# A change to a kernel

A Trainium2 kernel in raw Bass. Each change is traced through the code before it is run; then its result is given, and at the end why.

## The inputs

From the reference program:

~~~python
kernel_name = 'mk_flamingo_gated_d2_seqx_r4_046ee8'
~~~

The reference program's inputs, by name, type and shape:

~~~text
x: float32 [8, 256, 512]
ctx_2048: float32 [8, 256, 512]
g_xattn: float32 [2]
g_ffn: float32 [2]
L0_xattn_wq: float32 [512, 2048]
L0_xattn_wk: float32 [512, 512]
L0_xattn_wv: float32 [512, 512]
L0_xattn_wo: float32 [2048, 512]
L0_xattn_wk_ctx: float32 [512, 512]
L0_xattn_wv_ctx: float32 [512, 512]
L0_xattn_q_norm_w: float32 [128]
L0_xattn_k_norm_w: float32 [128]
L0_ffn_w_gate: float32 [512, 2048]
L0_ffn_w_up: float32 [512, 2048]
L0_ffn_w_down: float32 [2048, 512]
L1_ffn_w1: float32 [2048, 512]
L1_ffn_b1: float32 [2048]
L1_ffn_w2: float32 [512, 2048]
L1_ffn_b2: float32 [512]
~~~

## The kernel

This version passes the check below. Parts that the changes do not touch are left out, as marked.

~~~python
from contextlib import ExitStack
import numpy as np
import concourse.bass as bass
from concourse import mybir
F32 = mybir.dt.float32
F32R = mybir.dt.float32r
BF16 = mybir.dt.bfloat16
I32 = mybir.dt.int32
ALU = mybir.AluOpType
ACT = mybir.ActivationFunctionType
AX_X = mybir.AxisListType.X
P = 128
B, L, D = 8, 256, 512
PAIRS = B // 2
# ... lines 15 to 17 left out
HQ, HKV, HD = 16, 4, 128
GROUP = HQ // HKV
# ... lines 20 to 26 left out
class Counter:
    def __init__(self, sem, per):
        self.sem = sem
        self.per = per
    def start(self, eng):
        eng.sem_inc(self.sem, self.per)
    def at(self, turn, n):
        assert -self.per < n <= self.per
        return self.sem, turn * self.per + (self.per + n)
def wait_apart(eng, steps, turn, n, passed):
    eng.wait_ge(*steps.at(turn, n))
    eng.sem_inc(passed, 1)
# ... lines 39 to 44 left out
def three_passes(pe, out, terms, start=True, stop=True):
    for k, (wh, wl, xh, xl) in enumerate(terms):
# ... lines 47 to 50 left out
class Alloc:
# ... lines 52 to 60 left out
    def counter(self, name, per):
        return Counter(self.sem(name), per)
# ... lines 63 to 92 left out
class LayerNorm:
    def __init__(self, mem, x_arrived, x, spread=1):
# ... lines 95 to 103 left out
        self.passed = mem.sem("ln_passed")
    def statistics(self, dve, turn):
        dve.wait_ge(*self.x_arrived.at(turn, self.x_arrived.per))
        for t in range(TT):
            dve.bn_stats(self.bn[:, t, :], self.x[:, t, :]).then_inc(self.stats.sem, 1)
        for t in range(TT):
            wait_apart(dve, self.stats, turn, TT, self.passed)
# ... lines 111 to 126 left out
def turns(eng, body):
    with eng.Fori(0, PAIRS - 1) as turn:
        body(turn, True)
    body(PAIRS - 1, False)
def tile_steps(eng, step):
    def steps(turn, before, first, last):
        for t in range(first, last):
# ... lines 134 to 139 left out
    with eng.Fori(1, PAIRS) as turn:
        steps(turn, turn - 1, 0, TT)
    steps(PAIRS - 1, None, TT, 2 * TT)
# ... lines 143 to 146 left out
def keys_values(nc, io, c, scr):
    with ExitStack() as ctx:
# ... lines 149 to 154 left out
        weights = WeightSplit(mem, [(io[n].rearrange("(k p) n -> p k n", p=P), whole, w_hi[i][:], w_lo[i][:])
                                    for i, n in enumerate(names)])
# ... lines 157 to 161 left out
        ss = [mem.sb(f"ss{i}", [P, HKV]) for i in range(2)]
        sv = [mem.sb(f"sv{i}", [P, HKV]) for i in range(2)]
        rk = [mem.sb(f"rk{i}", [P, HKV]) for i in range(2)]
# ... lines 165 to 168 left out
        kt = [mem.sb(f"kt{s}", [P, HKV, TOK]) for s in range(SRC)]
        v_hi = [mem.sb(f"v_hi{s}", [P, TT, HKV * HD], F32R) for s in range(SRC)]
        v_lo = [mem.sb(f"v_lo{s}", [P, TT, HKV * HD], F32R) for s in range(SRC)]
# ... lines 172 to 201 left out
        passed = mem.sem("passed")
# ... lines 203 to 211 left out
        def _(sp):
# ... lines 213 to 230 left out
            def body(turn, more):
                if more:
                    sp.wait_ge(*T_full.at(turn, DC))
                    load_cx(turn + 1)
                    sp.wait_ge(*ln.xn_ready.at(turn, TT))
                    load_x(turn + 1)
                sp.wait_ge(*lo_done.at(turn, NB))
                sp.dma_start(scr.xt_hi[turn], t_hi[0][:].bitcast(F32)).then_inc(xt_stored.sem, 16)
                sp.dma_start(scr.xt_lo[turn], t_lo[0][:].bitcast(F32)).then_inc(xt_stored.sem, 16)
                for n in (TT, 2 * TT):
                    s, _ = source(n - 1)
                    wait_apart(sp, kt_done, turn, n, passed)
                    sp.dma_start(scr.k[turn, s], kt[s][:]).then_inc(kv_stored[s].sem, 16)
                    wait_apart(sp, v_done, turn, n, passed)
                    sp.dma_start(scr.v_hi[turn, s], v_hi[s][:].bitcast(F32)).then_inc(kv_stored[s].sem, 16)
                    sp.dma_start(scr.v_lo[turn, s], v_lo[s][:].bitcast(F32)).then_inc(kv_stored[s].sem, 16)
            turns(sp, body)
            for s in (xt_stored, *kv_stored):
                sp.wait_ge(s.sem, s.per * (PAIRS + 1))
        @block.gpsimd
        def _(pool):
# ... lines 252 to 256 left out
            def body(turn, more):
                for i in range(NT):
                    pool.wait_ge(*k_sums.at(turn, 2 * i + 2))
                    pool.wait_ge(*kn_ready.at(turn, i - 1))
                    pool.tensor_tensor(rk[i % 2][:], sv[i % 2][:], c.minus_half[:, 0:HKV],
                                       ALU.pow).then_inc(k_rstd.sem, 1)
                    if more and i == 2:
                        ln.gpsimd(pool, turn + 1, c.minus_half)
            ln.gpsimd(pool, 0, c.minus_half)
            turns(pool, body)
        @block.tensor
        def _(pe):
# ... lines 269 to 278 left out
            def turn_keys(turn, i):
                pe.wait_ge(*kn_ready.at(turn, i + 1))
                pe.wait_ge(*kt_done.at(turn, i - 1))
                for h in range(HKV):
# ... lines 283 to 291 left out
            def body(turn, more):
                for i in range(NT):
                    s, t = source(i)
                    if t == 0:
                        pe.wait_ge(*lo_done.at(turn, DC * (i // TT + 1)))
                    beside = [(turn, DC + 2 * t), (turn, DC + 2 * t + 1)] if s == 1 else \
                        [(turn + 1, 2 * t), (turn + 1, 2 * t + 1)] if more else []
                    if t >= 2:
                        beside = []
                    product(turn, i, wk[s], K[i % 2], k_mul, K_full)
                    for at in beside[:1]:
                        turn_bank(*at)
                    product(turn, i, wv[s], V[i % 2], v_done, V_full)
                    for at in beside[1:]:
                        turn_bank(*at)
                    if i >= 1:
                        turn_keys(turn, i - 1)
                turn_keys(turn, NT - 1)
            for n in range(DC):
                turn_bank(0, n)
            turns(pe, body)
        @block.scalar
        def _(act):
# ... lines 315 to 324 left out
            def keep_keys(turn, i):
                s, t = source(i)
                act.wait_ge(*KT_full.at(turn, i + 1))
                act.activation(kt[s][:, :, t * P:(t + 1) * P], KT[i % 2][:].rearrange("p (h q) -> p h q", h=HKV),
                               ACT.Copy).then_inc(kt_done.sem, 1)
            def body(turn, more):
                for i in range(NT):
                    s, t = source(i)
                    act.wait_ge(*K_full.at(turn, i + 1))
                    act.wait_ge(*k_sums.at(turn, 2 * (i - 2) + 1))
                    act.activation(sq[i % 2][:], K[i % 2][:], ACT.Square).then_inc(sq_done.sem, 1)
                    if t < 2:
                        for n in (2 * t, 2 * t + 1):
                            if s == 1:
                                split_hi(turn, DC + n)
                            elif more:
                                split_hi(turn + 1, n)
                    act.wait_ge(*V_full.at(turn, i + 1))
                    if t == 0:
                        act.wait_ge(*kv_stored[s].at(turn, 0))
                    act.activation(v_hi[s][:, t, :], V[i % 2][:], ACT.Copy).then_inc(v_hi_done.sem, 1)
                    if i >= 1:
                        keep_keys(turn, i - 1)
                keep_keys(turn, NT - 1)
# ... lines 349 to 354 left out
            turns(act, body)
        @block.vector
        def _(dve):
# ... lines 358 to 378 left out
            def body(turn, more):
                for i in range(NT):
                    s, t = source(i)
                    bank, r = K[i % 2][:], i % 2
                    dve.wait_ge(*sq_done.at(turn, i + 1))
                    dve.tensor_reduce(ss[r][:], sq[r][:].rearrange("p (h d) -> p h d", h=HKV), AX_X,
                                      ALU.add).then_inc(k_sums.sem, 1)
                    dve.wait_ge(*k_sums.at(turn, 2 * i + 1))
                    dve.wait_ge(*k_rstd.at(turn, i - 1))
                    dve.tensor_scalar(sv[r][:], ss[r][:], 1.0 / HD, EPS_RMS, ALU.mult, ALU.add).then_inc(k_sums.sem, 1)
                    if s == 0:
                        dve.tensor_tensor(by_head(by_cos[:]), by_head(bank), over_heads(cosw[:, t % 2, :], HKV), ALU.mult)
                        dve.tensor_tensor(by_head(by_sin[:]), halves(bank),
                                          over_heads(sinw[:, t % 2, :], HKV)[:, :, ::-1, :],
                                          ALU.mult).then_inc(k_mul.sem, 1)
                        dve.wait_ge(*k_mul.at(turn, i + 1))
                        dve.tensor_tensor(rotated[:], by_cos[:], by_sin[:], ALU.add).then_inc(k_add.sem, 1)
                        dve.wait_ge(*k_add.at(turn, t + 1))
                        src = rotated
                    else:
                        dve.tensor_tensor(by_cos[:].rearrange("p (h d) -> p h d", h=HKV),
                                          bank.rearrange("p (h d) -> p h d", h=HKV),
                                          kw[:].rearrange("p (a d) -> p a d", a=1).to_broadcast([P, HKV, HD]),
                                          ALU.mult).then_inc(k_mul.sem, 1)
                        dve.wait_ge(*k_mul.at(turn, i + 1))
                        src = by_cos
                    dve.wait_ge(*k_rstd.at(turn, i + 1))
                    dve.wait_ge(*KT_full.at(turn, i - 1))
                    dve.tensor_tensor(kn[r][:].rearrange("p (h d) -> p h d", h=HKV),
                                      src[:].rearrange("p (h d) -> p h d", h=HKV),
                                      rk[r][:].rearrange("p (h a) -> p h a", a=1).to_broadcast([P, HKV, HD]),
                                      ALU.mult).then_inc(kn_ready.sem, 1)
                    dve.wait_ge(*v_hi_done.at(turn, i + 1))
                    dve.tensor_tensor(v_lo[s][:, t, :], V[i % 2][:], v_hi[s][:, t, :].bitcast(F32),
                                      ALU.subtract).then_inc(v_done.sem, 1)
                    if t < 2:
                        for n in (2 * t, 2 * t + 1):
                            if s == 1:
                                split_lo(turn, DC + n)
                            elif more:
                                split_lo(turn + 1, n)
                    if more and i == 2:
                        ln.statistics(dve, turn + 1)
                    if more and i == 3:
                        ln.normalise(dve, turn + 1, T_full.at(turn + 1, 0))
            turns(dve, body)
def attention(nc, io, c, scr):
    with ExitStack() as ctx:
        mem = Alloc(ctx, nc, "at_")
        wq_hi = mem.sb("wq_hi", [P, DC, HQ * HD], F32R)
        wq_lo = mem.sb("wq_lo", [P, DC, HQ * HD], F32R)
# ... lines 430 to 433 left out
        k_ctx = mem.sb("k_ctx", [P, HKV, TOK])
        k_tok = mem.sb("k_tok", [P, HKV, TOK])
        v_hi = [mem.sb(f"v_hi{s}", [P, TT, HKV * HD], F32R) for s in range(2)]
        v_lo = [mem.sb(f"v_lo{s}", [P, TT, HKV * HD], F32R) for s in range(2)]
# ... lines 438 to 443 left out
        UNITS = HKV * 2 * 2
        S_N = UNITS * GROUP
# ... lines 446 to 448 left out
        rsum = mem.sb("rsum", [P, S_N])
        prob = [mem.sb(f"prob{i}", [P, GROUP, 2 * L]) for i in range(2)]
        weights = WeightSplit(mem, [(wq[:, :, g * GW:(g + 1) * GW], whole, wq_hi[:, :, g * GW:(g + 1) * GW],
                                     wq_lo[:, :, g * GW:(g + 1) * GW]) for g in range(HKV)], raw=prob)
        pt_hi = [mem.sb(f"pt_hi{i}", [P, GROUP * P], F32R) for i in range(4)]
        pt_lo = [mem.sb(f"pt_lo{i}", [P, GROUP * P], F32R) for i in range(4)]
        ot = [mem.sb(f"ot{i}", [P, GROUP, L]) for i in range(2)]
        cosw = mem.sb("cosw", [P, L])
        sinw = mem.sb("sinw", [P, L])
        qw = mem.sb("qw", [P, 1])
        mask_f = mem.sb("mask_f", [P, P])
        mask = mem.sb("mask", [P, P], BF16)
        S = [mem.bank(f"S{i}") for i in range(2)]
        PT = [mem.bank(f"PT{i}") for i in range(2)]
        O = mem.bank("O")
        Q = mem.bank("Q")
        R = mem.bank("R")
        units = [(g, b, qb) for g in range(HKV) for b in range(2) for qb in range(2)]
        blocks = [2 + qb + 1 for g, b, qb in units]
        first = [sum(blocks[:u]) for u in range(UNITS)]
        T_N = sum(blocks)
        def ahead(turn, more, u):
            g, i = divmod(u, GROUP)
            if u < UNITS - GROUP:
                return [(turn, GROUP * (g + 1) + i)]
            return [(turn + 1, i)] if more and u < UNITS else []
        xt_arrived = mem.counter("xt_arrived", 32)
        kv_arrived = [mem.counter(f"kv_arrived{g}", 96) for g in range(HKV)]
        Q_full = mem.counter("Q_full", HQ)
        q_sq = mem.counter("q_sq", HQ)
        R_full = mem.counter("R_full", HQ)
        r_read = mem.counter("r_read", HKV)
        r_ready = mem.counter("r_ready", HKV)
        q_mul = mem.counter("q_mul", HQ)
        q_ready = mem.counter("q_ready", HQ)
        S_full = mem.counter("S_full", S_N)
        max_done = mem.counter("max_done", S_N)
        bias_done = mem.counter("bias_done", S_N)
        exp_done = mem.counter("exp_done", S_N)
        rsum_done = mem.counter("rsum_done", S_N // 2)
        normed = mem.counter("normed", S_N)
        PT_full = mem.counter("PT_full", T_N)
        pt_hi_done = mem.counter("pt_hi_done", T_N)
        pt_done = mem.counter("pt_done", T_N)
        PV_done = mem.counter("PV_done", T_N)
        o_done = mem.counter("o_done", UNITS)
        o_stored = [mem.counter(f"o_stored{i}", HKV * 32) for i in range(2)]
        setup = mem.sem("setup")
        passed = mem.sem("passed")
        tables = mem.sem("tables")
        ctx.callback(mem.end)
# ... lines 500 to 506 stand in the diff
            sp.dma_start(qw[:], io["L0_xattn_q_norm_w"].rearrange("(p a) -> p a", a=1)).then_inc(setup, 16)
            sp.dma_start(mask_f[:], io["c_diag_mask"]).then_inc(setup, 16)
            def load_xt(turn):
                sp.dma_start(xt_hi[:].bitcast(F32), scr.xt_hi[turn]).then_inc(xt_arrived.sem, 16)
                sp.dma_start(xt_lo[:].bitcast(F32), scr.xt_lo[turn]).then_inc(xt_arrived.sem, 16)
            weights.load(sp, 0)
            load_xt(0)
            weights.load(sp, 1)
            def load_kv(turn, g):
                own = slice(g * HD, (g + 1) * HD)
                for s, k in ((1, k_ctx), (0, k_tok)):
                    sp.dma_start(k[:, g, :], scr.k[turn, s, :, g, :]).then_inc(kv_arrived[g].sem, 16)
                    for v, dram in ((v_hi[s], scr.v_hi), (v_lo[s], scr.v_lo)):
                        sp.dma_start(v[:, :, own].bitcast(F32), dram[turn, s, :, :, own]).then_inc(kv_arrived[g].sem, 16)
            for n in range(2, HKV):
# ... lines 522 to 533 stand in the diff
                s.start(pool)
            def add(turn, i):
                g, h = divmod(i, GROUP)
                pool.wait_ge(*q_mul.at(turn, i + 1))
                if h == 0:
                    pool.wait_ge(*S_full.at(turn, 16 * (g - 1)))
                pool.tensor_tensor(qt[g % 2][:, h, :], by_cos[i % 2][:], by_sin[i % 2][:],
                                   ALU.add).then_inc(q_ready.sem, 1)
            def factors(turn, g):
                pool.wait_ge(*r_read.at(turn, g + 1))
                pool.wait_ge(*exp_done.at(turn, 16 * (g - 1)))
                pool.tensor_tensor(rq[g % 2][:], qv[:], c.minus_half[:, 0:GROUP * TT],
                                   ALU.pow).then_inc(r_ready.sem, 1)
            def norm(turn, u, h):
                s = GROUP * u + h
                n = blocks[u] * P
                wait_apart(pool, rsum_done, turn, s // 2 + 1, passed)
                pool.tensor_scalar(prob[u % 2][:, h, 0:n], prob[u % 2][:, h, 0:n], rsum[:, s:s + 1], 1.0,
                                   ALU.mult, ALU.mult).then_inc(normed.sem, 1)
            def body(turn, more):
                for u in range(UNITS):
                    for h in range(GROUP):
                        norm(turn, u, h)
                    for t, i in ahead(turn, more, u):
                        if i % GROUP == GROUP - 1:
                            factors(t, i // GROUP)
                        add(t, i)
            for i in range(GROUP):
                add(0, i)
            factors(0, 0)
            turns(pool, body)
        @block.tensor
        def _(pe):
            for s in (Q_full, R_full, S_full, PT_full, PV_done):
                s.start(pe)
            pe.wait_ge(tables, 3)
            def project(turn, i):
                g = i // GROUP
                if i == 0:
                    pe.wait_ge(*xt_arrived.at(turn, 32))
                pe.wait_ge(weights.ready, g + 1)
                pe.wait_ge(*q_mul.at(turn, i))
                pe.wait_ge(*q_sq.at(turn, i))
                own = slice(i * HD, (i + 1) * HD)
                three_passes(pe, Q[:], [(wq_hi[:, k, own], wq_lo[:, k, own], xt_hi[:, k, :], xt_lo[:, k, :])
                                        for k in range(DC)]).then_inc(Q_full.sem, 1)
            def square_sums(turn, i):
                g, h = divmod(i, GROUP)
                pe.wait_ge(*q_sq.at(turn, i + 1))
                if h == 0:
                    pe.wait_ge(*r_read.at(turn, g))
# ... lines 585 to 588 left out
            def scores(turn, u, h):
                g, b, qb = units[u]
                s = GROUP * u + h
                if h == 0 and u % GROUP == 0:
                    pe.wait_ge(*kv_arrived[g].at(turn, 96))
                if u % GROUP == 0:
                    pe.wait_ge(*q_ready.at(turn, GROUP * g + h + 1))
                pe.wait_ge(*exp_done.at(turn, s - 1))
                bank = S[s % 2]
                q = qt[g % 2][:, h, b * L + qb * P:b * L + (qb + 1) * P]
                pe.matmul(bank[:, 0:L], q, k_ctx[:, g, b * L:(b + 1) * L], start=True, stop=True)
                pe.matmul(bank[:, L:L + (qb + 1) * P], q, k_tok[:, g, b * L:b * L + (qb + 1) * P],
                          start=True, stop=False)
                pe.matmul(bank[:, L + qb * P:L + (qb + 1) * P], c.ident_bf[:], mask[:],
                          start=False, stop=True).then_inc(S_full.sem, 1)
            def turn_probs(turn, u, kb):
                e = first[u] + kb
                pe.wait_ge(*pt_done.at(turn, e - 1))
                for h in range(GROUP):
                    if kb == 0:
                        pe.wait_ge(*normed.at(turn, GROUP * u + h + 1))
                    last = pe.transpose(PT[e % 2][:, h * P:(h + 1) * P], prob[u % 2][:, h, kb * P:(kb + 1) * P],
                                        c.ident[:])
                last.then_inc(PT_full.sem, 1)
            def values(turn, u, kb):
                g, b, qb = units[u]
                e = first[u] + kb
                pe.wait_ge(*pt_done.at(turn, e + 1))
                if kb == 0:
                    pe.wait_ge(*o_done.at(turn, u))
                s, at = 1 if kb < 2 else 0, (slice(None), 2 * b + kb % 2, slice(g * HD, (g + 1) * HD))
                three_passes(pe, O[:], [(v_hi[s][at], v_lo[s][at], pt_hi[e % 4][:], pt_lo[e % 4][:])],
                             start=(kb == 0), stop=(kb == blocks[u] - 1)).then_inc(PV_done.sem, 1)
            def body(turn, more):
                for u in range(UNITS + 1):
                    if u < UNITS:
                        scores(turn, u, 0)
                        scores(turn, u, 1)
                    if u >= 2 and blocks[u - 2] == 4:
                        values(turn, u - 2, 2)
                    if u >= 1:
                        turn_probs(turn, u - 1, 0)
                    if u >= 2:
                        values(turn, u - 2, blocks[u - 2] - 1)
                    if u >= 1:
                        turn_probs(turn, u - 1, 1)
                    for at in ahead(turn, more, u):
                        project(*at)
                    for i in range(2):
                        if u < UNITS:
                            scores(turn, u, 2 + i)
                        if u >= 1:
                            values(turn, u - 1, i)
                    if u >= 1:
                        turn_probs(turn, u - 1, 2)
                    for at in ahead(turn, more, u):
                        square_sums(*at)
                    if u >= 1 and blocks[u - 1] == 4:
                        turn_probs(turn, u - 1, 3)
                for kb in range(2, blocks[UNITS - 1]):
                    values(turn, UNITS - 1, kb)
            for i in range(GROUP):
                project(0, i)
                if i >= 1:
                    square_sums(0, i - 1)
            square_sums(0, GROUP - 1)
# ... lines 655 to 661 stand in the diff
                act.wait_ge(*R_full.at(turn, i - 1))
                act.activation(sq[i % 2][:], Q[:], ACT.Square).then_inc(q_sq.sem, 1)
            def exps(turn, u, h):
                g, b, qb = units[u]
                s = GROUP * u + h
                n = blocks[u] * P
                col = h * TT + 2 * b + qb
                act.wait_ge(*bias_done.at(turn, s + 1))
                if h == 0:
                    act.wait_ge(*PT_full.at(turn, first[u - 1] if u else first[UNITS - 1] - T_N))
                act.activation(prob[u % 2][:, h, 0:n], S[s % 2][:, 0:n], ACT.Exp, bias=bias[:, s:s + 1],
                               scale=rq[g % 2][:, col:col + 1], accum_out=sums[:, s:s + 1]).then_inc(exp_done.sem, 1)
            def keep_probs(turn, u, kb):
                e = first[u] + kb
                act.wait_ge(*PT_full.at(turn, e + 1))
                act.wait_ge(*PV_done.at(turn, e - 3))
                act.activation(pt_hi[e % 4][:], PT[e % 2][:], ACT.Copy).then_inc(pt_hi_done.sem, 1)
            def keep_output(turn, u):
                g, b, qb = units[u]
                act.wait_ge(*PV_done.at(turn, first[u] + blocks[u]))
                if qb == 0:
# ... lines 683 to 693 stand in the diff
                        exps(turn, u, 0)
                        exps(turn, u, 1)
                    if u >= 2:
                        keep_output(turn, u - 2)
                    if u >= 1:
                        keep_probs(turn, u - 1, 0)
                        keep_probs(turn, u - 1, 1)
                    for at in ahead(turn, more, u):
                        square(*at)
                    if u < UNITS:
                        exps(turn, u, 2)
                        exps(turn, u, 3)
                    if u >= 1:
                        for kb in range(2, blocks[u - 1]):
                            keep_probs(turn, u - 1, kb)
                keep_output(turn, UNITS - 1)
            for i in range(GROUP):
                weights.split_hi(act, i)
# ... lines 712 to 719 stand in the diff
                s.start(dve)
            dve.wait_ge(setup, 4 * 16)
            dve.tensor_scalar(cosw[:], cosw[:], qw[:, 0:1], None, ALU.mult).then_inc(tables, 1)
            dve.tensor_scalar(sinw[:], sinw[:], qw[:, 0:1], None, ALU.mult).then_inc(tables, 1)
            dve.tensor_copy(mask[:], mask_f[:]).then_inc(tables, 1)
            dve.wait_ge(tables, 3)
            def rotate(turn, i):
                r = i % 2
                dve.wait_ge(*Q_full.at(turn, i + 1))
                dve.wait_ge(*q_sq.at(turn, i + 1))
                dve.wait_ge(*q_ready.at(turn, i - 1))
                for out, bank, tab in ((by_cos[r][:], Q[:], cosw[:]),
                                       (by_sin[r][0:64, :], Q[64:128, :], sinw[64:128, :]),
                                       (by_sin[r][64:128, :], Q[0:64, :], sinw[0:64, :])):
                    n = out.shape[0]
                    last = dve.tensor_tensor(out.rearrange("p (b l) -> p b l", b=2),
                                             bank.rearrange("p (b l) -> p b l", b=2),
                                             tab.rearrange("p (a l) -> p a l", a=1).to_broadcast([n, 2, L]), ALU.mult)
                last.then_inc(q_mul.sem, 1)
            def factors(turn, g):
                dve.wait_ge(*R_full.at(turn, GROUP * (g + 1)))
                dve.wait_ge(*r_ready.at(turn, g))
                dve.tensor_scalar(qv[:], R[:, 0:GROUP * TT], EPS_RMS * HD, None, ALU.add).then_inc(r_read.sem, 1)
            def maximum(turn, u, h):
                g, b, qb = units[u]
                s = GROUP * u + h
                col = h * TT + 2 * b + qb
                dve.wait_ge(*S_full.at(turn, s + 1))
                dve.tensor_reduce(nmax[:, s:s + 1], S[s % 2][:, 0:blocks[u] * P], AX_X, ALU.max,
                                  negate=True).then_inc(max_done.sem, 1)
                dve.wait_ge(*max_done.at(turn, s + 1))
                if s % 16 == 0:
                    dve.wait_ge(*r_ready.at(turn, g + 1))
                dve.tensor_tensor(bias[:, s:s + 1], nmax[:, s:s + 1], rq[g % 2][:, col:col + 1],
                                  ALU.mult).then_inc(bias_done.sem, 1)
            def over_sums(turn, s):
                dve.wait_ge(*exp_done.at(turn, s + 2))
                dve.reciprocal(rsum[:, s:s + 2], sums[:, s:s + 2]).then_inc(rsum_done.sem, 1)
            def split_probs(turn, u, kb):
                i = first[u] + kb
                dve.wait_ge(*pt_hi_done.at(turn, i + 1))
                dve.tensor_tensor(pt_lo[i % 4][:], PT[i % 2][:], pt_hi[i % 4][:].bitcast(F32),
                                  ALU.subtract).then_inc(pt_done.sem, 1)
            def body(turn, more):
                for u in range(UNITS + 1):
                    if u < UNITS:
                        maximum(turn, u, 0)
                        maximum(turn, u, 1)
                    if u >= 1:
                        split_probs(turn, u - 1, 0)
                        split_probs(turn, u - 1, 1)
                    if u < UNITS:
                        over_sums(turn, GROUP * u)
                        maximum(turn, u, 2)
                        maximum(turn, u, 3)
                    if u >= 1:
                        split_probs(turn, u - 1, 2)
                    if u < UNITS:
                        over_sums(turn, GROUP * u + 2)
                    if u >= 1 and blocks[u - 1] == 4:
                        split_probs(turn, u - 1, 3)
                    for t, i in ahead(turn, more, u):
                        if i % GROUP == GROUP - 1:
                            factors(t, i // GROUP)
                        rotate(t, i)
# ... lines 785 to 788 left out
            turns(dve, body)
def down(nc, io, c, scr, tag, w, gate, x_from, x_to):
    with ExitStack() as ctx:
# ... lines 792 to 813 left out
        def _(sp):
            for s in (*a_arrived, *x_arrived, *y_stored):
                s.start(sp)
            def load_a(turn, t):
                sp.dma_start(a[t][:], scr.wide[turn, t]).then_inc(a_arrived[t].sem, 16)
# ... lines 819 to 832 left out
            with sp.Fori(0, PAIRS - 1) as turn:
# ... lines 834 to 841 left out
            for t in range(TT):
                store_y(PAIRS - 1, t)
            for s in y_stored:
                sp.wait_ge(s.sem, 16 * (PAIRS + 1))
        @block.tensor
        def _(pe):
            Y_full.start(pe)
            with pe.Fori(0, PAIRS) as turn:
# ... lines 850 to 861 left out
        def _(act):
# ... lines 863 to 874 left out
            with act.Fori(1, PAIRS) as turn:
# ... lines 876 to 878 left out
        def _(dve):
# ... lines 880 to 901 left out
            with dve.Fori(1, PAIRS) as turn:
# ... lines 903 to 909 left out
            add(PAIRS - 1, TT - 1)
def gate_up(nc, io, c, scr):
    with ExitStack() as ctx:
# ... lines 913 to 950 left out
        def _(sp):
            for s in (x_arrived, *h_stored):
                s.start(sp)
            sp.dma_start(x[:], scr.x[0][0]).then_inc(x_arrived.sem, 16)
            weights.load_all(sp)
            def body(turn, more):
                if more:
                    sp.wait_ge(*ln.xn_ready.at(turn, TT))
                    sp.dma_start(x[:], scr.x[0][turn + 1]).then_inc(x_arrived.sem, 16)
                for q in range(NC):
                    sp.wait_ge(*sparse.at(turn, SP * (q + 1)))
                    for t in range(TT):
                        sp.dma_start(scr.wide[turn, t, :, 4 * q:4 * q + 4, :],
                                     h[q % 2][:, :, t * P:(t + 1) * P]).then_inc(h_stored[q % 2].sem, 16)
            turns(sp, body)
            for s in h_stored:
                sp.wait_ge(s.sem, 2 * 64 * (PAIRS + 1))
        @block.gpsimd
        def _(pool):
            ln.rstd_ready.start(pool)
            with pool.Fori(0, PAIRS) as turn:
                ln.gpsimd(pool, turn, c.minus_half)
        @block.tensor
        def _(pe):
# ... lines 975 to 982 left out
            def body(turn, more):
                for i in range(IC):
                    q, j = divmod(i, 4)
                    if more and i == IC - 1:
                        turn_xn(turn + 1)
                    for n, bank, freed, full in (("g", G[i % 2], silu_done, G_full), ("u", U[i % 2], h_done, U_full)):
                        pe.wait_ge(weights.ready, 2 * q + (1 if n == "g" else 2))
                        pe.wait_ge(*freed.at(turn, i - 1))
                        for k in range(DC):
                            if i == 0 and n == "g":
                                pe.wait_ge(*lo_done.at(turn, k + 1))
                            last = three_passes(pe, bank[:], [(w_hi[n][q][:, k, j, :], w_lo[n][q][:, k, j, :],
                                                               n_hi[:, k, :], n_lo[:, k, :])],
                                                start=(k == 0), stop=(k == DC - 1))
                        last.then_inc(full.sem, 1)
            turn_xn(0)
            turns(pe, body)
        @block.scalar
        def _(act):
# ... lines 1002 to 1012 left out
            def body(turn, more):
                for i in range(IC):
                    act.wait_ge(*G_full.at(turn, i + 1))
                    act.wait_ge(*h_done.at(turn, i - 1))
                    act.activation(silu[i % 2][:], G[i % 2][:], ACT.Silu).then_inc(silu_done.sem, 1)
                    if i % 4 == 0 and i >= 4:
                        sizes(turn, i // 4 - 1)
                if more:
                    split_n(turn + 1)
                sizes(turn, NC - 1)
# ... lines 1023 to 1028 left out
            turns(act, body)
        @block.vector
        def _(dve):
# ... lines 1032 to 1074 left out
            def body(turn, more):
                for i in range(IC):
                    q, j = divmod(i, 4)
                    product(turn, i)
                    if more and i == 4:
                        ln.statistics(dve, turn + 1)
                    if more and i == 8:
                        ln.normalise(dve, turn + 1, T_full.at(turn + 1, 0))
                    if q >= 1 and j >= 1:
                        choose(turn, q - 1, j - 1)
                if more:
                    split_n(turn + 1)
                for step in range(3):
                    choose(turn, NC - 1, step)
# ... lines 1089 to 1094 left out
            turns(dve, body)
def cross(nc, io, c, scr):
    with ExitStack() as ctx:
# ... lines 1098 to 1106 left out
        NU = TT * HP
# ... lines 1108 to 1110 left out
        ot = [mem.sb(f"ot{i}", [P, D]) for i in range(2)]
        o = [mem.sb(f"o{i}", [P, D]) for i in range(2)]
        y = mem.sb("y", [P, TT, D])
        after = mem.sb("after", [P, P], I32)
# ... lines 1115 to 1132 left out
        exp_done = mem.counter("exp_done", NU)
        PT_full = mem.counter("PT_full", NU)
        pt_done = mem.counter("pt_done", NU)
        PV_done = mem.counter("PV_done", NU)
# ... lines 1137 to 1139 left out
        o_done = mem.counter("o_done", TT)
# ... lines 1141 to 1144 left out
        passed = mem.sem("passed")
# ... lines 1146 to 1155 left out
        def _(sp):
# ... lines 1157 to 1159 left out
            with sp.Fori(0, PAIRS) as turn:
                sp.wait_ge(*PV_done.at(turn, 0))
                sp.dma_start(cx[:], io["ctx_2048"][turn]).then_inc(cx_arrived.sem, 16)
                sp.wait_ge(*y_done.at(turn, 0))
                sp.dma_start(x[:], scr.x[1][turn]).then_inc(x_arrived.sem, 16)
        @block.gpsimd
        def _(pool):
            ln.rstd_ready.start(pool)
            with pool.Fori(0, PAIRS) as turn:
                ln.gpsimd(pool, turn, c.minus_half)
        @block.tensor
        def _(pe):
            for s in (T_full, S_full, PT_full, PV_done, O_turned):
                s.start(pe)
            pe.wait_ge(masks, 4)
            with pe.Fori(0, PAIRS) as turn:
# ... lines 1176 to 1189 left out
                def scores(u):
                    b, hp, qb = place(u)
                    t = 2 * b + qb
                    pe.wait_ge(*exp_done.at(turn, u - 3))
                    n = (qb + 1) * P
# ... lines 1195 to 1198 left out
                def turn_probs(u):
                    pe.wait_ge(*exp_done.at(turn, u + 1))
# ... lines 1201 to 1210 left out
                def values(u):
                    b, hp, qb = place(u)
                    pe.wait_ge(*pt_done.at(turn, u + 1))
                    if hp == 0:
                        pe.wait_ge(*o_done.at(turn, 2 * b + qb - 1))
                    for a in range(2):
                        head = 2 * hp + a
                        rows = slice(head % 4 * HD1, (head % 4 + 1) * HD1)
                        for kb in range(2):
                            last = pe.matmul(O[qb][rows, head // 4 * P:(head // 4 + 1) * P],
                                             cx[:, 2 * b + kb, head * HD1:(head + 1) * HD1], pt[u % 2][:, 2 * a + kb, :],
                                             start=(kb == 0), stop=(kb == 1))
                    last.then_inc(PV_done.sem, 1)
                def turn_outputs(t):
                    pe.wait_ge(*ot_done.at(turn, t + 1))
                    for k in range(DC):
                        last = pe.transpose(O[t % 2][:, k * P:(k + 1) * P], ot[t % 2][:, k * P:(k + 1) * P], c.ident[:])
# ... lines 1228 to 1244 left out
        def _(act):
            for s in (hi_done, t_kept, exp_done, pt_done, ot_done, y_stored):
                s.start(act)
            with act.Fori(0, PAIRS) as turn:
# ... lines 1249 to 1271 left out
                def keep_probs(u):
                    act.wait_ge(*PT_full.at(turn, u + 1))
                    act.wait_ge(*PV_done.at(turn, u - 1))
                    act.activation(pt[u % 2][:].rearrange("p a q -> p (a q)"), PT[u % 2][:],
                                   ACT.Copy).then_inc(pt_done.sem, 1)
                def keep_outputs(t):
                    act.wait_ge(*PV_done.at(turn, 2 * HP * (t // 2 + 1) - 1 + t % 2))
                    act.wait_ge(*O_turned.at(turn, t - 1))
                    act.activation(ot[t % 2][:], O[t % 2][:], ACT.Copy).then_inc(ot_done.sem, 1)
                for u in range(NU + 3):
                    if u >= 3:
                        keep_probs(u - 3)
                    if u < NU:
                        b, hp, qb = place(u)
                        act.wait_ge(*max_done.at(turn, u + 1))
                        act.wait_ge(*PT_full.at(turn, u - 3))
                        for a in range(2):
                            head = 2 * hp + a
                            last = act.activation(prob[u % 4][:, a, :], S[u % 4][:, a * L:(a + 1) * L], ACT.Exp,
                                                  bias=nmax[:, u, a:a + 1], accum_out=sums[:, 2 * b + qb, head:head + 1])
                        last.then_inc(exp_done.sem, 1)
# ... lines 1293 to 1298 left out
                act.dma_start(scr.x[2][turn], y[:]).then_inc(y_stored.sem, 16)
            act.wait_ge(y_stored.sem, 16 * (PAIRS + 1))
        @block.vector
        def _(dve):
            for s in (lo_done, t_kept_dve, masked_done, max_done, rsum_done, o_done, y_done, ln.stats, ln.xn_ready):
# ... lines 1304 to 1310 left out
            with dve.Fori(0, PAIRS) as turn:
# ... lines 1312 to 1334 left out
                def maximum(u):
                    b, hp, qb = place(u)
                    bank = S[u % 4][:].rearrange("p (a l) -> p a l", a=2)
                    wait_apart(dve, S_full, turn, u + 1, passed)
                    dve.copy_predicated(bank[:, :, qb * P:(qb + 1) * P],
# ... lines 1340 to 1343 left out
                def finish(t):
                    dve.wait_ge(*exp_done.at(turn, 2 * HP * (t // 2 + 1) - 1 + t % 2))
# ... lines 1346 to 1348 left out
                    dve.tensor_tensor(o[t % 2][:].rearrange("p (h d) -> p h d", h=H1),
                                      O[t % 2][:].rearrange("p (h d) -> p h d", h=H1),
                                      rsum[:, t, :].rearrange("p (h a) -> p h a", a=1).to_broadcast([P, H1, HD1]),
                                      ALU.mult).then_inc(o_done.sem, 1)
                    if t == 0:
                        dve.wait_ge(*y_stored.at(turn, 0))
                    dve.wait_ge(*o_done.at(turn, t + 1))
# ... lines 1356 to 1364 left out
def quantised_ffn(nc, io, c, scr, out):
    with ExitStack() as ctx:
# ... lines 1367 to 1380 left out
        junk = [mem.sb(f"junk{i}", [P, n]) for i, n in enumerate((D, INNER))]
# ... lines 1382 to 1438 left out
        def _(sp):
# ... lines 1440 to 1450 left out
            with sp.Fori(0, PAIRS) as turn:
                for t in range(TT):
                    sp.wait_ge(*xb_done.at(turn, t + 1 - TT))
                    sp.dma_start(x[:, t, :], scr.x[2][turn, :, t, :]).then_inc(x_arrived[t].sem, 16)
# ... lines 1455 to 1524 left out
        def _(act):
# ... lines 1526 to 1597 left out
            for s in y_stored:
                act.wait_ge(s.sem, 16 * (PAIRS + 1))
# ... lines 1600 to 1695 left out
class Scratch:
    def __init__(self, nc, kind="Internal"):
        def dram(name, shape, dt=F32):
            return nc.dram_tensor(name, shape, dt, kind=kind).ap()
        self.xt_hi = dram("xt_hi", [PAIRS, P, DC, TOK])
        self.xt_lo = dram("xt_lo", [PAIRS, P, DC, TOK])
        self.k = dram("keys", [PAIRS, 2, P, HKV, TOK])
        self.v_hi = dram("values_hi", [PAIRS, 2, P, TT, HKV * HD])
        self.v_lo = dram("values_lo", [PAIRS, 2, P, TT, HKV * HD])
        self.wide = dram("wide", [PAIRS, TT, P, IC, P])
        self.x = [dram(f"x_after{i}", [PAIRS, P, TT, D]) for i in range(3)]
# ... lines 1707 to 1715 left out
    after = np.arange(L)[None, :] > np.arange(L)[:, None]
# ... lines 1717 to 1725 left out
def build(nc, io, out, stages=(1, 2, 3, 4, 5, 6, 7), kind="Internal"):
# ... lines 1727 to 1730 left out
    with ExitStack() as ctx:
        c = Consts(ctx, nc)
        scr = Scratch(nc, kind)
        if 1 in stages:
            keys_values(nc, io, c, scr)
        if 2 in stages:
            attention(nc, io, c, scr)
        if 3 in stages:
            down(nc, io, c, scr, "o_", io["L0_xattn_wo"].rearrange("(i c p) n -> i p c n", p=P, c=4), 0, io["x"], scr.x[0])
        if 4 in stages:
            gate_up(nc, io, c, scr)
        if 5 in stages:
            down(nc, io, c, scr, "d_", io["L0_ffn_w_down"].rearrange("(i q j) n -> i q j n", j=4, q=P), 2,
                 scr.x[0], scr.x[1])
        if 6 in stages:
            cross(nc, io, c, scr)
        if 7 in stages:
            quantised_ffn(nc, io, c, scr, out)
# ... lines 1749 to 1765 left out
~~~

## The check

Each version is built for the chip and then run in the instruction-level simulator with its race detector on. The run must end, and the outputs must be finite and agree with the reference within bounds. A version can fail by a data race, a semaphore race, a deadlock, NaN or inf, wrong values, a read of memory that it has not written, or a refusal by the build. The simulator fills memory that was never written with NaN and refuses most reads of bytes that still belong to an earlier tile.

## Change 1, to the kernel above

~~~diff
--- before.py
+++ after.py
@@ -500,7 +500,7 @@
         block = ctx.enter_context(nc.Block())
         @block.sync
         def _(sp):
-            for s in (xt_arrived, *kv_arrived):
+            for s in (xt_arrived, *kv_arrived, *o_stored):
                 s.start(sp)
             sp.dma_start(cosw[:], io["c_cos_head"]).then_inc(setup, 16)
             sp.dma_start(sinw[:], io["c_sin_head"]).then_inc(setup, 16)
@@ -522,12 +522,21 @@
                 weights.load(sp, n)
             for g in range(HKV):
                 load_kv(0, g)
-            with sp.Fori(0, PAIRS - 1) as turn:
-                sp.wait_ge(*Q_full.at(turn, HQ))
-                load_xt(turn + 1)
-                for g in range(HKV):
-                    sp.wait_ge(*PV_done.at(turn, first[4 * g + 3] + blocks[4 * g + 3]))
-                    load_kv(turn + 1, g)
+            def body(turn, more):
+                for u, (g, b, qb) in enumerate(units):
+                    if more and u == UNITS - GROUP - 1:
+                        sp.wait_ge(*Q_full.at(turn, HQ))
+                        load_xt(turn + 1)
+                    if qb == 1:
+                        wait_apart(sp, o_done, turn, u + 1, passed)
+                        for t in range(2):
+                            sp.dma_start(scr.wide[turn, 2 * b + t, :, GROUP * g:GROUP * (g + 1), :],
+                                         ot[b][:, :, t * P:(t + 1) * P]).then_inc(o_stored[b].sem, 16)
+                    if more and b == 1 and qb == 1:
+                        load_kv(turn + 1, g)
+            turns(sp, body)
+            for s in o_stored:
+                sp.wait_ge(s.sem, s.per * (PAIRS + 1))
         @block.gpsimd
         def _(pool):
             for s in (r_ready, q_ready, normed):
@@ -655,7 +664,7 @@
             turns(pe, body)
         @block.scalar
         def _(act):
-            for s in (q_sq, exp_done, pt_hi_done, o_done, *o_stored):
+            for s in (q_sq, exp_done, pt_hi_done, o_done):
                 s.start(act)
             def square(turn, i):
                 act.wait_ge(*Q_full.at(turn, i + 1))
@@ -683,11 +692,6 @@
                     act.wait_ge(*o_stored[b].at(turn, 32 * g))
                 act.activation(ot[b][:, :, qb * P:(qb + 1) * P], O[:].rearrange("p (h q) -> p h q", h=GROUP),
                                ACT.Copy).then_inc(o_done.sem, 1)
-                if qb == 1:
-                    act.wait_ge(*o_done.at(turn, u + 1))
-                    for t in range(2):
-                        act.dma_start(scr.wide[turn, 2 * b + t, :, GROUP * g:GROUP * (g + 1), :],
-                                      ot[b][:, :, t * P:(t + 1) * P]).then_inc(o_stored[b].sem, 16)
             def body(turn, more):
                 for u in range(UNITS + 1):
                     if u < UNITS:
@@ -712,8 +716,6 @@
                 square(0, i)
             act.wait_ge(weights.ready, HKV)
             turns(act, body)
-            for s in o_stored:
-                act.wait_ge(s.sem, s.per * (PAIRS + 1))
         @block.vector
         def _(dve):
             for s in (r_read, q_mul, max_done, bias_done, rsum_done, pt_done):
~~~

### Trace

1. The hunks in order.
 - `sp` start list: adds `*o_stored`, so the base 128 of both counters now comes from `sp`.
 - `sp` loop: `Fori` over 3 turns becomes `turns(sp, body)`. It walks 16 units, reloads `xt_hi`/`xt_lo` at u = 11, stores `ot[b]` to `scr.wide` at qb = 1, and reloads `k_ctx`, `k_tok`, `v_hi`, `v_lo` at b = qb = 1. It ends with waits on `o_stored`. The reload's wait on `PV_done` is gone.
 - `act` start list: loses `*o_stored`.
 - `keep_output`: loses the wait on `o_done` and two DMAs.
 - End of `act`: loses the final `o_stored` waits.

2. Counter bases. `o_stored` has per = `HKV * 32` = 128. `sp` adds 128 once. `act` waits `o_stored[b].at(turn, 32 * g)` in the printed tail of the qb = 0 branch: for turn 0, g = 0 this is 128, met by the start alone. Could a DMA increment meet it instead? The first store into `o_stored[b]` needs `o_done` for unit (0, b, 1), which `act` produces after passing that wait. The start is therefore the only source. The base is added exactly once, since the same hunk set removes it from `act`.

3. Store waits. `wait_apart(sp, o_done, turn, u + 1, passed)` with per 16: turn 0, u = 1 gives 18; turn 1, u = 7 gives 16 + 16 + 8 = 40; turn 3, u = 15 gives 48 + 32 = 80. `act` raises `o_done` once per unit in order, from 16, so 18 means units 0 and 1 both written. The DMA reads `ot[b][:, :, t*P:(t+1)*P]` for t = 0 and 1; t = 0 is the qb = 0 half, t = 1 the qb = 1 half. Both activations complete before the count is reached, because each increment hangs on its activation. The wait removed from `act` served only this DMA's read, and `sp` now makes the same wait.

4. Reuse of `ot[b]`. For g = 1, b = 0, turn 0, `act` waits 128 + 32 = 160. The group 0 stores contribute 16 each, 32 in all. The Trainium skill's DMA page warns that two DMAs in flight on one semaphore can let a smaller threshold pass early. Here the threshold is the full sum of everything issued: the next store on that semaphore needs `o_done` of unit 5, which lies behind this wait. For turn 1, g = 0 the value is 256 = 128 + 4·32, again the full sum. The qb = 1 write follows its qb = 0 write on `act`, which has already waited. Ordered.

5. Does the reload of keys and values still wait for their readers? Formerly `PV_done.at(turn, first[4*g+3] + blocks[4*g+3])`. Now the last wait before `load_kv(turn + 1, g)` is `o_done` at 4g + 4. `keep_output(turn, 4g+3)` begins with `act.wait_ge(*PV_done.at(turn, first[u] + blocks[u]))`, the same value with u = 4g + 3, and its activation raises `o_done`. So that `o_done` implies the old condition. The scores of unit 4g + 3, the last readers of `k_ctx[:, g]` and `k_tok[:, g]`, are issued on `pe` before that unit's values; the tensor engine page states that matmuls start and complete in program order. Values of later groups read other `own` columns. Covered.

6. Reload of `xt`. At u = 11 with `more`, `Q_full.at(turn, 16)` comes first. `ahead` gives heads 4 to 15 for u = 0 to 11, so the sixteenth projection is in `pe` iteration 11. All readers of the old `xt` are finished by that count. The next reader, `project(turn + 1, 0)`, waits `xt_arrived.at(turn + 1, 32)` at u = 12. Its 32 is the full sum of two DMAs.

7. Can that form a cycle? Before the reload, `sp` has waited for `o_done` 2, 4, 6, 8, 10. `o_done` 10 is `keep_output(9)`, in `act` iteration 11, needing the last value block of unit 9. `pe` issues `values(turn, u - 2, ...)` with u = 11 before the projection of that same iteration. Nothing there needs the new `xt`. `Q_full` 16 needs `q_mul` and `q_sq` of head 14, both from iteration 10. So `sp` loads while `pe` can be stopped at most in iteration 12. A placement after the store of unit 11 would be different: `o_done` 12 needs `act` iteration 13, while `pe` would be held at u = 12. The diff tests u == UNITS - GROUP - 1 = 11 ahead of the qb test, which avoids that cycle.

8. Cycle through the stores: `act` at unit (g, b, 0) waits for stores of (g - 1, b). For u = 12 (g = 3, b = 0) that is the store of u = 9, issued on `sp` before the `Q_full` wait. For u = 14 it is the store of u = 11, which follows the `xt` reload; its `Q_full` wait depends on iteration 11 only. For turn 1, u = 0, it is the store of u = 13 in turn 0, issued after `load_kv(1, 2)`, which has no blocking wait in it. Does next turn's `kv_arrived[3]` matter early? It is read at u = 12 of turn 1, while `load_kv(1, 3)` follows `o_done` 16 of turn 0. `kv_arrived[0]` for turn 1 follows `o_done` 4. No circle.

9. Start-up. `sp` issues weight loads and `load_kv(0, g)` before the body, as earlier. Inner waits of `weights.load` are left out, but they release raw buffers during `act`'s printed set-up splits, before `act` starts `turns`. They do not depend on a store.

10. `passed`. `pool` increments it in `norm`, and now `sp` does too, 8 times per turn. Within the printed attention code nothing waits on it, so no wait can be met by the wrong increment. Its cleanup is in `mem.end`, whose text is left out; the added increments are inside the block like `pool`'s.

11. Last turn and end. `body(PAIRS - 1, False)` stores all eight pairs and loads nothing, so `scr.k[4]` is never addressed. Final waits are 128·5 = 640 = 128 + 4 turns · 4 groups · 32. Every store has landed before `sp` leaves the block, ahead of `down` reading `scr.wide`.

12. Operands and names. The stores keep the same SBUF source and DRAM target; SP may issue plain DMAs just as ACT may. `units`, `first`, `ot`, `o_done`, `passed` are all defined above the block. With `o_done` removed from `act`'s own waits, `keep_probs` and `square` keep their own waits on `PT_full`, `PV_done`, `Q_full`, `R_full`. The larger register-addressed loop body on `sp` shows no printed limit that it crosses.

13. Weighing. The riskiest new access is `load_kv(turn + 1, g)` without its `PV_done` wait; `act.wait_ge(*PV_done.at(turn, first[u] + blocks[u]))` ahead of the `o_done` increment closes it. The second risk, the `xt` reload behind stores, is closed by its place at u = 11 before the unit 11 wait. No fault was found, so the forecast is a pass, with small residual doubt over unprinted builder limits.

Verdict before the run: it passes the check (chance of passing: 90 in 100).

### Result

The version passed the check.

## Why change 1 passed

A near version deadlocked:

~~~text
DeadlockException: Deadlock detected!
simulate(): machine quiescent with 7 timeline(s) still parked — deadlock:
  Core 0: PE waits for SP, SP waits for ACT, ACT waits for PE.
  The program has branches, so an instruction said to be still to come may never run.
  Core 0: PE is stuck at I-3730 (EventSemaphore, just before kernel.py:47): at_xt_arrived (Sem104) is 64 and must be >= 96. SP I-1818 (DMACopy, kernel.py:510) would add 16, but comes 17 instructions after I-1778, where SP is stuck; 1 more instruction would add to it.
[cut]
~~~

From that version to this one:

~~~diff
--- before.py
+++ after.py
@@ -525,5 +525,5 @@
             def body(turn, more):
                 for u, (g, b, qb) in enumerate(units):
-                    if more and u == UNITS - GROUP:
+                    if more and u == UNITS - GROUP - 1:
                         sp.wait_ge(*Q_full.at(turn, HQ))
                         load_xt(turn + 1)
~~~

The most breakable place is where `sp` reloads `xt` among its new stores. `if more and u == UNITS - GROUP - 1` fires at u = 11, ahead of `if qb == 1` in the same iteration. `load_xt(turn + 1)` is therefore issued before `sp` waits for unit 11's output.

The near version tested u = 12, so in turn 0 `sp` first waited for `o_done.at(0, 12)` = 28. That increment is `keep_output(11)`, in `act` iteration 13, after `PV_done` covers all four blocks of unit 11. `pe` issues `values(turn, 11, 0)` and `values(turn, 11, 1)` in iteration 12 after `project(*at)`, and the other two in iteration 13. But `project(1, 0)` waits for `xt_arrived.at(1, 32)` = 96.

The message matches: PE at 64 needing 96, SP stuck at I-1778 before DMACopy I-1818, and the ring PE, SP, ACT. The printed part does not show SP's wait, but it says that SP waits for ACT, and `o_done` is the only count in this `sp` loop that `act` raises; the last such wait ahead of the load is the one for unit 11.

At u = 11 `sp` has waited only up to `o_done` for unit 9, and `Q_full` 16 comes from iteration 11. Neither needs the new `xt`. The deciding rule comes from the code: `sp` issues in order, and each load must precede any wait that depends on its consumer.

The trace in hindsight. The forecast was right. Step 7 decided it: it found that "`o_done` 12 needs `act` iteration 13, while `pe` would be held at u = 12", which is the cycle the near version ran into. Step 13 ranks this second, behind the key and value reload that step 5 closes. Recounted: `o_stored` waits 128, 160, 256 and 640, `o_done` waits 18, 40 and 80, and eight increments of `passed` per turn all hold. Step 9 rests on left-out weight-loading lines, step 10 partly on the left-out text of `mem.end`, and step 12 on no printed limit for the larger loop body. The pass settles all three for the build and the simulator; a chip run is not run.

To carry over. When stores move onto the engine that also issues loads, check for each load that no wait issued before it depends on the work that waits for that load, and test the neighbouring loop positions by hand.
